# A change to a kernel

A Trainium2 kernel in raw Bass. Each change is traced through the code before it is run; then its result is given, and at the end why.

## The inputs

From the reference program:

~~~python
kernel_name = 'mk_seq_postln_d1_jaxref_r8_d91f28'
~~~

The reference program's inputs, by name, type and shape:

~~~text
L0_attn_x: float32 [8, 512, 256]
L0_attn_w_qkv: float32 [256, 768]
L0_attn_w_out: float32 [256, 256]
L0_ffn_gate_w: float32 [16, 256]
L0_ffn_gate_b: float32 [16]
L0_ffn_w1: float32 [16, 176, 256]
L0_ffn_b1: float32 [16, 176]
L0_ffn_w2: float32 [16, 256, 176]
L0_ffn_b2: float32 [16, 256]
L0_ffn_w3: float32 [16, 176, 256]
L0_ffn_b3: float32 [16, 176]
L0_ffn_ws1: float32 [352, 256]
L0_ffn_bs1: float32 [352]
L0_ffn_ws2: float32 [256, 352]
L0_ffn_bs2: float32 [256]
L0_ffn_ws3: float32 [352, 256]
L0_ffn_bs3: float32 [352]
~~~

## The kernel

This version passes the check below. Parts that the changes do not touch are left out, as marked.

~~~python
from contextlib import ExitStack
import numpy as np
import concourse.bass as bass
from concourse import mybir
P = 128
B, S, D = 8, 512, 256
HEADS, HD = 16, 16
E, H, HS, TOP_K = 16, 176, 352, 6
KD = D // P
QT = S // P
GH = 4
NG = HEADS // GH
SUBS = 8
STACK = 6 * HD
SHIFT_ROWS = 3
Q_BLOCKS = (0, 0, 0, 1, 1, 2)
K_BLOCKS = (0, 1, 2, 0, 1, 0)
# ... lines 18 to 46 left out
ST_BANKS, SM_BANKS = 2, 3
assert SF % ST_BANKS == 0
SCORE_FILLS = (
    [(3, (h,)) for h in range(4)] + [(2, (h,)) for h in range(4)] + [(1, (0, 1)), (1, (2, 3)), (0, (0, 1, 2, 3))]
)
FILLS_OF_SUB = [
    [2, 1, 2, 2, 0, 2, 0, 2],
    [2, 1, 2, 1, 1, 2, 0, 2],
    [2, 1, 2, 1, 1, 2, 0, 2],
# ... lines 56 to 62 stand in the diff
}
REST_AT = {(0, 2): 0, (0, 3): 1, (0, 6): 2, (0, 7): 3}
PARTS_AT = {(0, 3): 0, (0, 4): 1, (0, 7): 2, (1, 0): 3}
SUM_AT = {(1, 4): 0, (1, 6): 1}
STATS_AT = {(1, 5): 0, (1, 6): 1}
INVERSE_AT = (1, 7)
NORMALIZE_AT = {(2, 1): 0, (2, 2): 1}
ROUTE_AT = {(3, 1): 0, (3, 2): 1, (3, 4): 2, (3, 5): 3, (3, 6): 4}
SOFTMAX_AT = (3, 2)
# ... lines 72 to 81 left out
MAXIMA_AHEAD = [
    [1, 2, 2, 1, 2, 2, 0, 0],
    [1, 1, 2, 0, 2, 2, 0, 0],
    [1, 2, 2, 1, 1, 2, 0, 2],
    [1, 2, 2, 1, 1, 2, 0, 0],
]
PROBS_AHEAD = [
    [2, 2, 2, 2, 1, 2, 1, 2],
    [2, 2, 2, 2, 1, 2, 1, 2],
# ... lines 91 to 100 stand in the diff
SCATTERS_AT.update({(1, s): 1 for s in (2, 3, 4, 5)})
SCATTERS_AT.update({(2, s): 1 for s in (0, 1, 2, 3, 6, 7)})
SCATTERS_AT.update({(3, s): 2 if s in (2, 4, 6) else 1 for s in range(SUBS)})
RANK_AT = (0, 0)
ROWS_TILE = 1
FIRST_W_AT = {(0, 4): 0, (1, 0): 1, (1, 4): 2, (2, 0): 3, (2, 4): 4, (3, 0): 5}
EPILOGUE_AT = {2: "t0", 3: "t1", 5: "p0", 6: "p1", 9: "x0", 10: "x1", 12: "r", 15: "d"}
INVERSE_TILE, NORMALIZE_TILE, SOFTMAX_TILE, STORE_X1_TILE, RANK_TILE = 7, 8, 13, 11, 16
TABLE_TILES, FIRST_W_BEHIND_TABLES = (17, 18, 20), 17
# ... lines 110 to 124 left out
def key_of(stage, g=None):
    return [k for k in MISC if MISC[k] == stage and g in (None, k[0])][0]
def has(b, g, stage):
    first, last = isinstance(b, int) and b == 0, isinstance(b, int) and b == B - 1
    if first and stage in BATCH_BEFORE:
        return False
    return not (last and (stage in NEXT_BATCH or (stage == "m" and g == NG - 1)))
MISC_FIRST = [k for k in MISC if has(0, k[0], MISC[k])]
def fill_of(n, b=1):
    return n % 2, (b - 1) * (len(MISC) // 2) + (n + 1) // 2
def fill_no(b, key):
    if isinstance(b, int) and b == 0:
        return fill_of(len(PROLOGUE) + MISC_FIRST.index(key) + 1)
    keys = list(MISC)
    if isinstance(b, int) and b == B - 1:
        keys = [k for k in keys if has(b, k[0], MISC[k])]
    return fill_of(len(PROLOGUE) + len(MISC_FIRST) + keys.index(key) + 1, b)
FILLS_BEFORE_EPILOGUE = (
    len(PROLOGUE) + len(MISC_FIRST) + (B - 2) * len(MISC) + len([k for k in MISC if has(B - 1, k[0], MISC[k])])
)
assert len(MISC) % 2 == 0
def epilogue_fill(stage):
    return fill_of(FILLS_BEFORE_EPILOGUE + EPILOGUE.index(stage) + 1)
def postln_layer(nc, xT, x, wqk, wv, wo, gw, gb, ws, we, b13, b2s, out):
# ... lines 149 to 154 left out
    def sem(name):
        return ctx.enter_context(nc.semaphore(name))
    def sb(name, shape, dt=fp32, where=ctx):
        return where.enter_context(nc.sbuf_tensor(name, shape, dt))
    def sa(name, shape, dt=fp32):
        return sb(name, shape, dt, phase_a)
    with ctx:
# ... lines 162 to 182 left out
        stack_q, stack_k = [None, None], [None, None]
        stack_q[0] = sa("stack_q0", [P, HEADS, S], bf16)
        stack_k[0] = sa("stack_k0", [P, HEADS, S], bf16)
        parts = [[sa(f"{n}_{p}", [P, 2, S], bf16) for p in ("h", "m", "l")] for n in ("q", "k")]
        rest = sa("rest", [P, 2, S])
# ... lines 188 to 191 left out
        stack_q[1] = sa("stack_q1", [P, HEADS, S], bf16)
        stack_k[1] = sa("stack_k1", [P, HEADS, S], bf16)
        probs = [sa(f"probs{kt}", [P, GH, S - P * kt]) for kt in range(QT)]
        values = [sa(f"values{n}", [P, QT, HEADS, 32]) for n in range(2)]
# ... lines 196 to 222 left out
        before = sa("before", [P, P], bf16)
# ... lines 224 to 271 left out
        x1T_late = [sb(f"x1T_late{n}", [P, 2, KD, HT_TOK], f32r) for n in range(HALVES - HC1 - 2)]
        fin_stats = sb("fin_stats", [P, HALVES, HALF, 6])
        fin_mv = sb("fin_mv", [P, HALVES, HALF, 2])
        fin_var = sb("fin_var", [P, HALVES, HALF])
        fin_rstd = sb("fin_rstd", [P, HALVES, HALF])
        fin_shift = sb("fin_shift", [P, HALVES, HALF])
        psum = ctx.enter_context(nc.psum_tensor("psum", [P, 8, S], fp32))
        st = [psum[:, n, :] for n in range(ST_BANKS)]
        sm = [psum[:, n, :] for n in (2, 4, 5)]
        ov = psum[:, 6, :]
        shared = [psum[:, n, :] for n in (3, 7)]
        shared_late = [psum[:, n, :] for n in (6, 7)]
        PROLOGUE_BANKS = [psum[:, n, :] for n in (0, 1, 2, 3, 6, 7)]
        uv_ps = [psum[:, n, :] for n in range(2)]
        y_ps = [psum[:, 4 + n, :] for n in range(2)]
        xt_ps = [psum[:, n, :] for n in (2, 6)]
        ht_ps = [psum[:, n, :] for n in (3, 7)]
        tables_ps = psum[:, 3, :]
        wqk_loaded = sem("wqk_loaded")
        w_loaded = sem("w_loaded")
        gw_loaded = sem("gw_loaded")
        xT_loaded = sem("xT_loaded")
        xres_loaded = sem("xres_loaded")
        cleared = sem("cleared")
        ones_set = sem("ones_set")
        consts = sem("consts")
        w_hi_done = sem("w_hi_done")
        w_lo_done = sem("w_lo_done")
        xT_hi_done = sem("xT_hi_done")
        xT_lo_done = sem("xT_lo_done")
        misc_full = [sem(f"misc_full{n}") for n in range(2)]
        misc_free = [sem(f"misc_free{n}") for n in range(2)]
# ... lines 304 to 310 stand in the diff
        shift_loaded = sem("shift_loaded")
        st_full = sem("st_full")
        exp_done = sem("exp_done")
        mask_done = sem("mask_done")
        pv_done = sem("pv_done")
        attn_T_done = sem("attn_T_done")
        rows_full = sem("rows_full")
        rows_used = sem("rows_used")
        recip_done = sem("recip_done")
# ... lines 320 to 397 left out
            body(0, True, False)
            with eng.Fori(0, BLOCKS // UNROLL - 2) as turn:
                body(UNROLL * turn + UNROLL, False, False)
            body(BLOCKS - UNROLL, False, True)
        @block.sync
        def _(sp):
            sp.dma_start(wqk_raw, wqk).then_inc(wqk_loaded, 16)
            sp.dma_start(xT_raw[:], xT[0]).then_inc(xT_loaded, 16)
            sp.dma_start(wv_raw, wv).then_inc(w_loaded, 16)
# ... lines 407 to 421 stand in the diff
                    sp.dma_start(
                        stack_q[par][STACK + j:STACK + j + 1, GH * g:GH * g + GH, :], shift_parts[gpar][j][:]
                    ).then_inc(shift_loaded, 16)
            def iteration(b, par):
                last = isinstance(b, int) and b == LAST
                first = isinstance(b, int) and b == 0
                if not last:
                    sp.wait_ge(xT_lo_done, b + 2)
                    sp.dma_start(xT_raw[:], xT[b + 2]).then_inc(xT_loaded, 16)
# ... lines 431 to 433 left out
                if not last:
                    if not first:
                        sp.wait_ge(st_full, SF * NG * b)
                    load_stack(b + 1, 1 - par, 0)
                load_shift(4 * b + 1, par, 1, 1)
                if last:
                    load_w(3)
                if not last:
                    load_stack(b + 1, 1 - par, 1)
                load_shift(4 * b + 2, par, 0, 2)
# ... lines 444 to 449 left out
                load_shift(4 * b + 3, par, 1, 3)
# ... lines 451 to 453 left out
                if not first:
                    store_x1(b - 1, 1 - par)
                if not last:
                    load_shift(4 * b + 4, 1 - par, 0, 0)
# ... lines 458 to 463 left out
                if i >= 2:
                    sp.wait_ge(wt_lo, i - 1)
                if i < ST:
                    sp.dma_start(w_raw[i % 2][:, 0:6 * P], ws[i]).then_inc(wt_loaded[i % 2], 16)
                else:
                    sp.dma_start(w_raw[i % 2][:], we[W_ORDER[i - ST]]).then_inc(wt_loaded[i % 2], 16)
            def load_x1T(hc, buf, loaded):
                sp.wait_ge(x1_stored, STORED * (hc // 2 + 2))
# ... lines 472 to 478 stand in the diff
                load_w(1)
                load_x1T(0, X1T[0], x1T_loaded[0])
                load_x1T(1, X1T[1], x1T_loaded[1])
            def store_pads():
                sp.wait_ge(pad_rows_done, 1)
                for e in range(0, E, 4):
                    rows = nc.values_load_multi_w_load_instructions(
                        pad_rows[0:1, e:e + 4], engines=[mybir.EngineType.SP], min_val=0, max_val=UNUSED_ROW,
# ... lines 487 to 514 left out
            def load_final(i):
                rows = slice(i * HT_TOK, i * HT_TOK + HT_TOK)
                for dst, src in ((fin_x, x1_d), (fin_z, z_d)):
                    sp.dma_start(dst[i][:], src[rows].rearrange("(q p) d -> p q d", p=P)).then_inc(fin_loaded[i], 16)
            def store_final(k):
                i = FINAL_ORDER[k]
                sp.wait_ge(fin_done, k + 1)
                sp.dma_start(out[i // 2, :, 2 * (i % 2):2 * (i % 2) + 2, :], fin_x[i][:]).then_inc(out_stored, 16)
            table = tables[:].rearrange("o q j -> o (q j)")
# ... lines 524 to 539 stand in the diff
            sp.wait_ge(small_loaded, 32)
            late = T_ALL + P - HC1 * HT_TOK
            sp.dma_start(z_d[HC1 * HT_TOK:T_ALL + P].rearrange("(q p) d -> p q d", p=P),
                         b2_rows[:].unsqueeze(1).to_broadcast([P, late // P, D])).then_inc(z_set, 16)
            sp.dma_start(x1_d[T_ALL:T_ALL + P], b2_rows[:]).then_inc(z_set, 16)
            sp.wait_ge(cleared, CLEARED)
            sp.wait_ge(consts, CONSTS)
            sp.dma_start(xs_d[UNUSED_ROW:UNUSED_ROW + P, :], pad_block[:]).then_inc(pad_stored, 16)
            for b in range(B):
# ... lines 549 to 553 left out
            for n, buf in enumerate(x1T_late):
# ... lines 555 to 563 left out
        def _(pe):
            def fill(no, banks=shared):
                bank, count = no
                pe.wait_ge(misc_free[bank], count - 1)
                return banks[bank], misc_full[bank]
            def three_pass(dst, lhs, rhs):
                n = 0
                for k in range(KD):
                    for a, b in PARTS3:
                        last = nc.tensor.matmul(dst, lhs(a, k), rhs(b, k), start=n == 0, stop=n == 3 * KD - 1)
                        n += 1
                return last
            def scores_for_max(G, par, g, f):
                n = FILLS * G + f
                bank = n % SM_BANKS
# ... lines 579 to 582 left out
                for i, h in enumerate(heads):
                    head = GH * g + h
                    dst = sm[bank][:, i * width:(i + 1) * width]
                    nc.tensor.matmul(dst, stack_q[par][0:STACK, head, qt * P:qt * P + P],
                                     stack_k[par][0:STACK, head, 0:width], start=True, stop=False)
                    last = nc.tensor.matmul(dst[:, width - P:width], ident_bf[:], causal[:], start=False, stop=True)
                last.then_inc(sm_full, 1)
            def scores(G, par, g, s):
                for f in PROB_FILLS_OF_SUB[s]:
                    kt, heads = PROB_FILLS[f]
                    n = SF * G + f
                    if not (isinstance(n, int) and n < ST_BANKS):
                        pe.wait_ge(exp_done, n - (ST_BANKS - 1))
                    width = S - kt * P
                    for i, h in enumerate(heads):
                        head = GH * g + h
                        last = nc.tensor.matmul(st[f % ST_BANKS][:, i * width:(i + 1) * width],
                                                stack_k[par][0:STACK + SHIFT_ROWS, head, kt * P:kt * P + P],
                                                stack_q[par][0:STACK + SHIFT_ROWS, head, kt * P:S],
                                                start=True, stop=True)
                    last.then_inc(st_full, 1)
            def attend(G, par, g, kt):
                if kt == 0 and not (isinstance(G, int) and G == 0):
                    pe.wait_ge(rows_used, G)
                pe.wait_ge(mask_done, 4 * G + (kt + 1))
                for j in range(GH):
                    last = nc.tensor.matmul(ov[32 * j:32 * j + 32, kt * P:S], values[par][:, kt, GH * g + j, :],
# ... lines 610 to 612 left out
            def project_qk(misc, full, nb, tile):
                if tile == 0:
                    pe.wait_ge(xT_lo_done, nb + 1)
                three_pass(misc, lambda a, k: WQK[a][:, k, tile, :], lambda b, k: XT[b][:, k, :]).then_inc(
                    full, 1)
            def project_v(misc, full, f):
                for j in range(2):
                    qt = 2 * f + j
                    last = three_pass(misc[:, j * D:j * D + D], lambda a, k: XT[a][:, k, qt * P:qt * P + P],
                                      lambda b, k: WV[b][:, k, :])
                last.then_inc(full, 1)
            def transpose_max(misc, full, G, gpar):
                pe.wait_ge(sm_free, FILLS * G + FILLS)
                nc.tensor.transpose(misc[0:E, 0:P], rowmax[gpar][:].rearrange("p h q -> p (h q)"), ident[:]).then_inc(
# ... lines 627 to 632 left out
            def transpose_rows(misc, full, src, k):
                for qt in range(QT):
                    last = nc.tensor.transpose(misc[:, qt * P:qt * P + P], src[:, qt, k * P:k * P + P], ident[:])
                last.then_inc(full, 1)
            def project_out(misc, full, t, f):
                pe.wait_ge(t_lo_done, 4 * t + 2)
                for j in range(2):
                    qt = 2 * f + j
                    last = three_pass(misc[:, j * D:j * D + D],
# ... lines 642 to 644 left out
            def route(misc, full, t):
                pe.wait_ge(t_lo_done, 4 * t + 4)
                for qt in range(QT):
                    dst = misc[:, 2 * E * qt:2 * E * qt + 2 * E]
                    for k in range(KD):
                        nc.tensor.matmul(dst, t_hi[:, k, qt * P:qt * P + P], GW[:, k, :], start=k == 0, stop=False)
                    for k in range(KD):
                        last = nc.tensor.matmul(dst[:, 0:E], t_lo[:, k, qt * P:qt * P + P], GW[:, k, 0:E],
                                                start=False, stop=k == KD - 1)
                last.then_inc(full, 1)
            def rank(misc, full, t):
                pe.wait_ge(router_step, STEPS_R * (t + 1))
                nc.tensor.matmul(misc[:, 0:QT * E], before[:], chosen[:].rearrange("p q e -> p (q e)"), start=True,
                                 stop=False, skip_group_check=True)
                for qt in range(QT):
                    if qt < QT - 1:
                        nc.tensor.matmul(misc[:, (qt + 1) * E:QT * E], ones_bf[:],
                                         chosen[:, qt, :].unsqueeze(1).to_broadcast([P, QT - 1 - qt, E]),
                                         start=False, stop=False, skip_group_check=True)
                    last = nc.tensor.matmul(misc[:, QT * E:QT * E + E], ones_bf[:], chosen[:, qt, :], start=False,
                                            stop=qt == QT - 1, skip_group_check=True)
                last.then_inc(full, 1)
            def misc_stage(b, g, stage, bank, tp=0):
                misc, full = bank
                if stage in QK:
                    project_qk(misc, full, b + 1, QK.index(stage))
                elif stage[0] == "v":
                    project_v(misc, full, int(stage[1]))
                elif stage == "m":
                    transpose_max(misc, full, 4 * b + (g + 1), (g + 1) % 2)
                elif stage[0] == "t":
                    if stage == "t0":
                        pe.wait_ge(rows_used, NG * b)
                    transpose_rows(misc, full, attn, int(stage[1]))
                elif stage[0] == "p":
                    project_out(misc, full, b - 1, int(stage[1]))
                elif stage[0] == "x":
                    if stage == "x0":
                        pe.wait_ge(x1_done, 2 * b)
                    transpose_rows(misc, full, x1p[tp], int(stage[1]))
                elif stage == "r":
                    route(misc, full, b - 1)
                else:
                    rank(misc, full, b - 1)
            def iteration(b, par):
# ... lines 690 to 696 stand in the diff
                        for step in PE_ORDER[g][s]:
                            if step == "P":
# ... lines 699 to 705 stand in the diff
                                if s in ATTEND_AT:
                                    attend(G - 1, par if g else 1 - par, (g - 1) % NG, ATTEND_AT[s])
                                if s == ROWS_AT:
                                    transpose_out(G - 1)
                            if step == "A" and s == ATTEND_FIRST_AT:
                                attend(G, par, g, 0)
                            if step == "M" and stage and has(b, g, stage):
                                misc_stage(b, g, stage, fill(fill_no(b, (g, s))), 1 - par)
            pe.wait_ge(consts, CONSTS)
            for _ in range(WARM_UP):
                nc.tensor.matmul(ov[:, 0:P], ident[:], ident[:], start=True, stop=True)
            for n, stage in enumerate(PROLOGUE[:-1]):
                if stage in ("q0", "v0"):
# ... lines 719 to 725 stand in the diff
                    if (G, f) == (1, 1):
                        for bank in range(2):
                            pe.wait_ge(misc_free[bank], 3)
                        transpose_max(*fill(fill_of(len(PROLOGUE))), 0, 0)
            pe.wait_ge(ones_set, 2)
            pe.wait_ge(w_lo_done, 4)
            for b in range(B):
                iteration(b, b % 2)
            def epilogue(t):
# ... lines 735 to 758 left out
            def shared_down(T):
# ... lines 760 to 765 left out
                for j in range(HALF):
                    for m, (a, b) in enumerate(PARTS3):
# ... lines 768 to 821 left out
            def blocks(j0, first, last):
# ... lines 823 to 855 left out
            by_blocks(pe, blocks)
# ... lines 857 to 869 left out
        def _(act):
            def copy(dst, src, scale=1.0):
                return nc.scalar.activation(dst, src, ACT.Copy, scale=scale)
            def probabilities(G, fills):
                for f in fills:
# ... lines 875 to 877 left out
                    if not (isinstance(G, int) and G == 0):
# ... lines 879 to 882 left out
            def split_w(i):
# ... lines 884 to 901 left out
                if i < ST:
                    copy(W[0][:, i], w_raw[i % 2][:, 0:6 * P].rearrange("p (s n) -> p s n", s=6)).then_inc(wt_hi, 1)
                else:
                    if i == ST:
                        act.wait_ge(mask_set, 3)
                    copy(w_all[:, e, 0, 0:W2_AT], w_raw[i % 2][:, 0:W2_AT])
                    copy(w_all[:, e, 0, W2_AT:W_COLS], w_raw[i % 2][:, W2_AT:W_COLS], row_mask[:, 0:1]).then_inc(
                        wt_hi, 1)
            def split_x(nb):
                act.wait_ge(xT_loaded, 16 * (nb + 1))
                copy(XT[0][:], xT_raw[:]).then_inc(xT_hi_done, 1)
            def transposed(misc, k):
                copy(t_hi[:, k, :], misc)
                return copy(t_raw[:, k, :], misc)
            def misc_stage(b, g, stage, no, misc=None):
                t = b - 1
                if stage in ("p0", "p1", "r", "d"):
                    return
                bank, count = no
                act.wait_ge(misc_full[bank], count)
                if misc is None:
# ... lines 923 to 935 stand in the diff
                    dst = values[(b + 1) % 2 if isinstance(b, int) else g][:, 2 * f:2 * f + 2, :, 0:HD]
                    copy(dst, misc.rearrange("p (q h d) -> p q h d", q=2, h=HEADS)).then_inc(misc_free[bank], 1)
                elif stage == "m":
                    G = 4 * b + (g + 1)
                    if not (isinstance(G, int) and G == 0):
                        act.wait_ge(shift_step, 3 * G)
                    if not (isinstance(G, int) and G < 2):
                        act.wait_ge(shift_loaded, 48 * (G - 1))
                    copy(shift_parts[(g + 1) % 2][0][:], misc[0:E, 0:P], -1.0)
                    copy(shift[:], misc[0:E, 0:P], -1.0).then_inc(misc_free[bank], 1)
                elif stage[0] == "t":
                    k = int(stage[1])
                    if k == 0:
                        act.wait_ge(x1_stored, STORED * (t + 1))
                    transposed(misc, k).then_inc(misc_free[bank], 1)
                elif stage[0] == "x":
                    k = int(stage[1])
                    act.wait_ge(t_lo_done, 4 * t + (k + 1))
# ... lines 954 to 960 stand in the diff
                    act.wait_ge(recip_done, G)
                copy(attn_T[:], ov).then_inc(attn_T_done, 1)
            def router_softmax(t):
                act.wait_ge(router_step, STEPS_R * t + 3)
                nc.scalar.activation(expo[:], logits[:], ACT.Exp).then_inc(router_exp, 1)
            def iteration(b, par):
                whole = isinstance(b, int)
                for g in range(NG):
                    G = 4 * b + g
                    for s in range(SUBS):
# ... lines 971 to 974 left out
                        if stage and has(b, g, stage):
                            misc_stage(b, 1 - par if stage[0] == "v" else g, stage, fill_no(b, (g, s)))
# ... lines 977 to 986 left out
            copy(WQK[0][:].rearrange("p k t m -> p (k t m)"), wqk_raw).then_inc(w_hi_done, 1)
            split_x(0)
            act.wait_ge(w_loaded, 32)
            copy(WV[0][:].rearrange("p k n -> p (k n)"), wv_raw).then_inc(w_hi_done, 1)
            copy(WO[0][:].rearrange("p k n -> p (k n)"), wo_raw).then_inc(w_hi_done, 1)
            act.wait_ge(gw_loaded, 32)
            copy(GW[:, :, 0:E], gw_raw[:]).then_inc(w_hi_done, 1)
            for n, stage in enumerate(PROLOGUE[:-1]):
                misc_stage(-1, 0, stage, fill_of(n + 1), PROLOGUE_BANKS[n])
            split_x(1)
            misc_stage(-1, 3, "m", fill_of(len(PROLOGUE)))
# ... lines 998 to 1015 left out
            def high(T):
# ... lines 1017 to 1019 left out
                copy(h_hi[T % 2][:], hidden[T % 2][:]).then_inc(h_hi_done, 1)
            def high_x(j0, k, early):
# ... lines 1022 to 1024 left out
                copy(xb_hi[k % 2][:], xt_ps[k % 2][:, 0:D].rearrange("p (d t) -> p d t", d=KD)).then_inc(x_hi_done, 1)
            def high_h(j0, k, early):
# ... lines 1027 to 1031 left out
                copy(hb_hi[k % 2][0:HK], ht_ps[k % 2][0:HK, 0:D].rearrange("p (d t) -> p d t", d=KD)).then_inc(
# ... lines 1033 to 1038 left out
            def weigh(j0, k, early):
# ... lines 1040 to 1046 left out
                nc.scalar.activation(y_sb[k % 4][:], y_ps[k % 2][:, 0:D], ACT.Copy,
                                     scale=combine[:, k:k + 1]).then_inc(y_out, 1)
            def blocks(j0, first, last):
# ... lines 1050 to 1057 left out
            def normalized(m):
                i = FINAL_ORDER[m]
                act.wait_ge(fin_shift_done, m // 2 + 1)
                for q in range(HALF):
                    last = nc.scalar.activation(fin_x[i][:, q, :], fin_x[i][:, q, :], ACT.Identity,
                                                bias=fin_shift[:, m, q:q + 1], scale=fin_rstd[:, m, q:q + 1])
# ... lines 1064 to 1099 left out
            by_blocks(act, blocks)
# ... lines 1101 to 1118 left out
        def _(dve):
            def split_w(i):
                dve.wait_ge(wt_hi, i + 1)
                if i < ST:
                    nc.vector.tensor_tensor(W[1][:, i],
                                            w_raw[i % 2][:, 0:6 * P].rearrange("p (s n) -> p s n", s=6),
                                            W[0][:, i].bitcast(fp32), ALU.subtract).then_inc(wt_lo, 1)
                else:
                    e = W_ORDER[i - ST]
                    nc.vector.tensor_tensor(w_all[:, e, 1, :], w_raw[i % 2][:], w_all[:, e, 0, :].bitcast(fp32),
                                            ALU.subtract).then_inc(wt_lo, 1)
# ... lines 1130 to 1145 left out
            def normalize(buf, done, tiles=range(QT)):
                for qt in tiles:
                    last = nc.vector.tensor_scalar(buf[:, qt, 0:D], buf[:, qt, 0:D], mean_var[:, qt, 0:1],
                                                   rstd[:, qt:qt + 1], ALU.subtract, ALU.mult)
                last.then_inc(done, 1)
            def misc_stage(b, tp, stage, no):
                t = b - 1
                if stage[0] == "p":
                    f = int(stage[1])
                    bank, count = no
                    dve.wait_ge(misc_full[bank], count)
                    if f == 0:
                        dve.wait_ge(xres_loaded, 16 * (t + 1))
                        if not (isinstance(t, int) and t < 2):
                            dve.wait_ge(scattered[tp], (t - tp) * (8 * SCATTERS))
                    nc.vector.tensor_tensor(x1p[tp][:, 2 * f:2 * f + 2, 0:D],
                                            banks_of(b)[bank].rearrange("p (q d) -> p q d", q=2),
                                            x_res[:, 2 * f:2 * f + 2, :], ALU.add).then_inc(misc_free[bank], 1)
            def attn_stats(b, tp, f, no):
                dve.wait_ge(misc_free[no[0]], no[1])
                layer_norm_stats(x1p[tp], f, ln_step, 4 * (b - 1))
            def banks_of(b):
                return shared_late if isinstance(b, int) and b == B else shared
# ... lines 1169 to 1175 stand in the diff
                    xT_lo_done, 1)
            def split_shift(G, gpar, no, step):
                high, mid, low = shift_parts[gpar]
                if step == 0:
                    dve.wait_ge(misc_free[no[0]], no[1])
                    nc.vector.tensor_tensor(shift_rest[:], shift[:], high[:], ALU.subtract).then_inc(shift_step, 1)
                elif step == 1:
                    dve.wait_ge(shift_step, 3 * G + 1)
                    nc.vector.tensor_copy(mid[:], shift_rest[:]).then_inc(shift_step, 1)
                else:
                    dve.wait_ge(shift_step, 3 * G + 2)
                    nc.vector.tensor_tensor(low[:], shift_rest[:], mid[:], ALU.subtract).then_inc(shift_step, 1)
            def rows_recip(G):
                dve.wait_ge(rows_full, G + 1)
                rows = ov.rearrange("p (q h c) -> p q h c", q=QT, h=GH)
                nc.vector.reciprocal(recip[:], rows[:, :, :, HD]).then_inc(recip_done, 1)
            def norm_rows(G, g):
                dve.wait_ge(recip_done, G + 1)
                rows = ov.rearrange("p (q h c) -> p q h c", q=QT, h=GH)
                dst = attn[:, :, g * GH * HD:(g + 1) * GH * HD]
                nc.vector.tensor_tensor(dst.rearrange("p q (h d) -> p q h d", h=GH), rows[:, :, :, 0:HD],
                                        recip[:].unsqueeze(3).to_broadcast([P, QT, GH, HD]),
                                        ALU.mult).then_inc(rows_used, 1)
            def route(t, tp, no, part):
                base = STEPS_R * t
                if part == 0:
# ... lines 1202 to 1205 left out
                    nc.vector.tensor_tensor(logits[:], rows[:, :, 0:E], logit_lo[:], ALU.add).then_inc(
                        misc_free[no[0]], 1)
                elif part == 1:
                    dve.wait_ge(misc_free[no[0]], no[1])
                    nc.vector.reduce_max(top[:], logits[:], AX.X).then_inc(router_step, 1)
                    dve.wait_ge(router_step, base + 2)
                    nc.vector.tensor_tensor(logits[:], logits[:], top[:].unsqueeze(2).to_broadcast([P, QT, E]),
                                            ALU.subtract).then_inc(router_step, 1)
                elif part == 2:
# ... lines 1215 to 1221 left out
                elif part == 3:
# ... lines 1223 to 1231 left out
                else:
# ... lines 1233 to 1238 left out
                    if not (isinstance(t, int) and t < 2):
# ... lines 1240 to 1245 left out
            def rank(t, tp, no):
                bank, count = no
                full = banks_of(t + 1)[bank]
                dve.wait_ge(misc_full[bank], count)
# ... lines 1250 to 1252 left out
                nc.vector.tensor_tensor(carry[:], full[:, QT * E:QT * E + E], carry[:], ALU.add).then_inc(
                    misc_free[bank], 1)
# ... lines 1255 to 1261 left out
                nc.vector.tensor_scalar(index[tp][:].rearrange("p (q k) -> p q k", q=QT), top_place[:, :, 0:TOP_K],
                                        1.0, None, ALU.subtract).then_inc(index_done, 1)
            def expert_rows(no):
                dve.wait_ge(misc_free[no[0]], no[1])
                nc.vector.tensor_scalar(pad_rows[:], carry[0:1, :], 1.0, None, ALU.subtract).then_inc(pad_rows_done, 1)
# ... lines 1267 to 1298 left out
            def iteration(b, par):
                whole = isinstance(b, int)
                for g in range(NG):
                    G = 4 * b + g
                    for s in range(SUBS):
# ... lines 1304 to 1306 left out
                        if shifts:
                            split_shift(G + 1, (g + 1) % 2, fill_no(b, key_of("m", g)), 2 * SHIFT_AT[g, s])
# ... lines 1309 to 1312 left out
                        if shifts and SHIFT_AT[g, s] == 0:
                            split_shift(G + 1, (g + 1) % 2, fill_no(b, key_of("m", g)), 1)
                        if s == RECIP_AT and not first_group:
                            rows_recip(G - 1)
                        if (g, s) == RANK_AT and not (whole and b < 2):
                            rank(b - 2, par, fill_no(b - 1, key_of("d")))
                        if not (whole and b == 0):
                            if (g, s) in SUM_AT:
                                stage = f"p{SUM_AT[g, s]}"
                                misc_stage(b, 1 - par, stage, fill_no(b, key_of(stage)))
                            if (g, s) in STATS_AT:
                                f = STATS_AT[g, s]
                                attn_stats(b, 1 - par, f, fill_no(b, key_of(f"p{f}")))
                            if (g, s) in NORMALIZE_AT:
                                f = NORMALIZE_AT[g, s]
                                dve.wait_ge(rstd_step, 2 * b)
                                normalize(x1p[1 - par], x1_done, (2 * f, 2 * f + 1))
                            if (g, s) in ROUTE_AT:
                                route(b - 1, 1 - par, fill_no(b, key_of("r")), ROUTE_AT[g, s])
# ... lines 1332 to 1335 left out
                        if (g, s) in REST_AT and not (whole and b == LAST):
                            tile = REST_AT[g, s]
                            rest_of(b + 1, tile, fill_no(b, key_of(QK[tile])))
                        if (g, s) == LOW_X_AT and not (whole and b == LAST):
                            low_x_of(b + 2)
            def epilogue(t):
                if t == 0:
                    rank(LAST - 1, 1 - LAST % 2, fill_no(LAST, key_of("d")))
# ... lines 1344 to 1355 left out
                if stage == "r":
                    for part in range(2):
                        route(LAST, LAST % 2, no, part)
                if t == SOFTMAX_TILE:
                    for part in range(2, 5):
                        route(LAST, LAST % 2, no, part)
# ... lines 1362 to 1369 left out
            def ones(n):
                rows = stack_k[n][STACK:STACK + SHIFT_ROWS, :, :].rearrange("p h t -> p (h t)").bitcast(fp32)
# ... lines 1372 to 1378 left out
            for n, ((hi, lo), raw, names) in enumerate(
# ... lines 1380 to 1382 left out
                nc.vector.tensor_tensor(lo[:].rearrange(names), raw, hi[:].bitcast(fp32).rearrange(names),
                                        ALU.subtract).then_inc(w_lo_done, 1)
                if n == 0:
                    dve.wait_ge(xT_hi_done, 1)
                    nc.vector.tensor_tensor(XT[1][:], xT_raw[:], XT[0][:].bitcast(fp32), ALU.subtract).then_inc(
                        xT_lo_done, 1)
            dve.wait_ge(w_hi_done, 4)
            nc.vector.tensor_tensor(GW[:, :, E:2 * E], gw_raw[:], GW[:, :, 0:E].bitcast(fp32),
                                    ALU.subtract).then_inc(w_lo_done, 1)
# ... lines 1392 to 1398 stand in the diff
            nc.vector.tensor_tensor(row_mask[:], scan_ones[:, 0:1], ident[:, BIAS_AT + 1:BIAS_AT + 2],
                                    ALU.subtract).then_inc(mask_set, 1)
            dve.wait_ge(mask_set, 2)
            nc.vector.tensor_tensor(row_mask[:], row_mask[:], ident[:, BIAS_AT + 3:BIAS_AT + 4],
                                    ALU.subtract).then_inc(mask_set, 1)
            ones(1)
            for G in range(2):
                for f in range(FILLS):
                    maxima(G, G, f, G)
                    if G == 1 and f in (2, 3, 4):
                        split_shift(0, 0, fill_of(len(PROLOGUE)), f - 2)
# ... lines 1410 to 1417 left out
            def low(T):
                dve.wait_ge(h_hi_done, T + 1)
                nc.vector.tensor_tensor(h_lo[T % 2][:], hidden[T % 2][:], h_hi[T % 2][:].bitcast(fp32),
                                        ALU.subtract).then_inc(h_lo_done, 1)
# ... lines 1422 to 1427 left out
            def low_x(j0, k, early):
                dve.wait_ge(x_hi_done, j0 + (k + 1))
                nc.vector.tensor_tensor(xb_lo[k % 2][:], xt_ps[k % 2][:, 0:D].rearrange("p (d t) -> p d t", d=KD),
                                        xb_hi[k % 2][:].bitcast(fp32), ALU.subtract).then_inc(x_lo_done, 1)
            def low_h(j0, k):
                dve.wait_ge(hb_hi_done, j0 + (k + 1))
                nc.vector.tensor_tensor(hb_lo[k % 2][0:HK], ht_ps[k % 2][0:HK, 0:D].rearrange("p (d t) -> p d t", d=KD),
                                        hb_hi[k % 2][0:HK].bitcast(fp32), ALU.subtract).then_inc(hb_lo_done, 1)
# ... lines 1436 to 1445 left out
            def blocks(j0, first, last):
# ... lines 1447 to 1494 left out
            by_blocks(dve, blocks)
# ... lines 1496 to 1513 left out
        def _(pool):
# ... lines 1515 to 1520 left out
            def split_x(nb):
                pool.wait_ge(xT_hi_done, nb + 1)
                nc.gpsimd.tensor_tensor(XT[1][:], xT_raw[:], XT[0][:].bitcast(fp32), ALU.subtract).then_inc(
                    xT_lo_done, 1)
            def misc_stage(b, g, stage, no):
                t = b - 1
                if stage[0] in "tx":
                    k = int(stage[1])
                    pool.wait_ge(misc_free[no[0]], no[1])
# ... lines 1530 to 1538 stand in the diff
                pool.wait_ge(ready, 4 * c + 4)
                settle(pool, passed_pool)
                nc.gpsimd.tensor_scalar(var_eps[:, tiles], mean_var[:, tiles, 1], EPS, None, ALU.add).then_inc(
                    step, 1)
                pool.wait_ge(step, 2 * c + 1)
                nc.gpsimd.tensor_tensor(rstd[:, tiles], var_eps[:, tiles], half_neg[:, tiles], ALU.pow).then_inc(
                    step, 1)
            def iteration(b, par):
                whole = isinstance(b, int)
                for g in range(NG):
                    G = 4 * b + g
                    for s in range(SUBS):
# ... lines 1551 to 1555 left out
                        if stage and has(b, g, stage):
                            misc_stage(b, g, stage, fill_no(b, (g, s)))
                        if (g, s) in PARTS_AT and not (whole and b == LAST):
                            last_part(b + 1, PARTS_AT[g, s])
                        if (g, s) in SCATTERS_AT and not (whole and b < 2):
                            done = sum(SCATTERS_AT[k] for k in SCATTERS_AT if k < (g, s))
                            for n in range(done, done + SCATTERS_AT[g, s]):
                                scatter(b - 2, par, n)
# ... lines 1564 to 1574 left out
            for n in range(2):
                nc.gpsimd.memset(values[n][:, :, :, HD:32], 0.0).then_inc(cleared, 1)
# ... lines 1577 to 1586 left out
            for n in range(2):
                nc.gpsimd.memset(values[n][:, :, :, HD:HD + 1], 1.0).then_inc(consts, 1)
# ... lines 1589 to 1613 left out
            def low(T):
                pool.wait_ge(h_hi_done, T + 1)
                nc.gpsimd.tensor_tensor(h_lo[T % 2][:], hidden[T % 2][:], h_hi[T % 2][:].bitcast(fp32),
                                        ALU.subtract).then_inc(h_lo_done, 1)
# ... lines 1618 to 1641 left out
            def blocks(j0, first, last):
# ... lines 1643 to 1655 left out
            by_blocks(pool, blocks)
# ... lines 1657 to 1665 left out
                    low(T)
                if m == 0:
                    final_sum(0)
                    final_sum(1)
                if m >= 2 and m % 2 == 0:
                    final_inverse((m - 2) // 2)
                if m + 2 < HALVES:
                    final_sum(m + 2)
            final_inverse(HALVES // 2 - 1)
# ... lines 1675 to 1682 stand in the diff
    padded = np.zeros((ST * P, D), np.float32)
    for n, (w, bias) in enumerate((("L0_ffn_ws1", "L0_ffn_bs1"), ("L0_ffn_ws3", "L0_ffn_bs3"))):
        padded[0:HS] = f[w]
        ws[:, :, 2 * n:2 * n + 2, :] = padded.reshape(ST, P, KD, P).transpose(0, 3, 2, 1)
        column = np.zeros(ST * P, np.float32)
        column[0:HS] = f[bias]
        b13[:, n, :] = column.reshape(ST, P).T
    padded[0:HS] = f["L0_ffn_ws2"].T
    ws[:, :, 4:6, :] = padded.reshape(ST, P, KD, P)
    we = np.zeros((E, P, W_COLS), np.float32)
    for n, name in enumerate(("L0_ffn_w1", "L0_ffn_w3")):
        w = f[name].transpose(0, 2, 1).reshape(E, KD, P, H)
        for k in range(KD):
            we[:, :, k * UP + n * H:k * UP + n * H + H] = w[:, k]
    w2 = f["L0_ffn_w2"].transpose(0, 2, 1).reshape(E, KD, HK, D)
# ... lines 1698 to 1703 left out
    return {
        "xT": np.concatenate([x, x[:1]]).reshape(B + 1, S, KD, P).transpose(0, 3, 2, 1),
        "x": x.reshape(B, QT, P, D).transpose(0, 2, 1, 3),
        "wqk": wqk,
        "wv": wv,
        "wo": f["L0_attn_w_out"].reshape(KD, P, D).transpose(1, 0, 2).reshape(P, KD * D),
        "gw": f["L0_ffn_gate_w"].T.reshape(KD, P, E).transpose(1, 0, 2),
# ... lines 1711 to 1716 left out
def kernel(**inputs):
# ... lines 1718 to 1728 left out
    return np.ascontiguousarray(got.transpose(0, 2, 1, 3)).reshape(B, S, D)
~~~

## The check

Each version is built for the chip and then run in the instruction-level simulator with its race detector on. The run must end, and the outputs must be finite and agree with the reference within bounds. A version can fail by a data race, a semaphore race, a deadlock, NaN or inf, wrong values, a read of memory that it has not written, or a refusal by the build. The simulator fills memory that was never written with NaN and refuses most reads of bytes that still belong to an earlier tile.

## Change 1, to the kernel above

~~~diff
--- before.py
+++ after.py
@@ -56,7 +56,7 @@
     [2, 1, 2, 1, 1, 2, 1, 1],
 ]
 MISC = {
-    (0, 0): "m", (0, 1): "q0", (0, 2): "q1", (0, 3): "v0", (0, 4): "v1", (0, 5): "k0", (0, 6): "k1", (0, 7): "t0",
+    (0, 0): "m", (0, 1): "q0", (0, 2): "k0", (0, 3): "v0", (0, 4): "v1", (0, 5): "q1", (0, 6): "k1", (0, 7): "t0",
     (1, 1): "t1", (1, 2): "m", (1, 4): "p0", (1, 5): "p1",
     (2, 1): "m", (2, 4): "x0", (2, 5): "x1",
     (3, 0): "m", (3, 1): "r", (3, 7): "d",
@@ -91,10 +91,10 @@
     [1, 2, 1, 2, 1, 2, 1, 2],
     [2, 0, 2, 0, 1, 2, 1, 2],
 ]
-NEXT_BATCH = ("q0", "q1", "k0", "k1", "v0", "v1")
+NEXT_BATCH = ("q0", "k0", "q1", "k1", "v0", "v1")
 QK = NEXT_BATCH[:4]
 BATCH_BEFORE = ("t0", "t1", "p0", "p1", "x0", "x1", "r", "d")
-PROLOGUE = ["q0", "q1", "k0", "k1", "v0", "v1", "m"]
+PROLOGUE = ["q0", "k0", "q1", "k1", "v0", "v1", "m"]
 EPILOGUE = list(BATCH_BEFORE)
 WARM_UP = 9
 SCATTERS_AT = {(0, 1): 1, (0, 4): 1, (0, 6): 1}
@@ -304,7 +304,7 @@
         rest_done = sem("rest_done")
         part_m_done = sem("part_m_done")
         part_l_done = sem("part_l_done")
-        stack_loaded = sem("stack_loaded")
+        stack_loaded = [sem(f"stack_loaded{n}") for n in range(2)]
         sm_full = sem("sm_full")
         sm_free = sem("sm_free")
         shift_step = sem("shift_step")
@@ -407,15 +407,20 @@
             sp.dma_start(wo_raw, wo).then_inc(w_loaded, 16)
             sp.dma_start(gw_raw[:], gw).then_inc(gw_loaded, 16)
             sp.dma_start(gate_b[:], gb).then_inc(gw_loaded, 16)
-            def load_stack(nb, par, n):
-                dst, blocks = ((stack_q[par], Q_BLOCKS), (stack_k[par], K_BLOCKS))[n]
-                bank, count = fill_no(nb - 1, key_of(QK[2 * n + 1]))
-                for part, (ready, value) in enumerate(((misc_free[bank], count), (part_m_done, 4 * nb + 2 * n + 2),
-                                                       (part_l_done, 4 * nb + 2 * n + 2))):
+            def load_stack(nb, par, half):
+                stacks = ((stack_q[par], Q_BLOCKS), (stack_k[par], K_BLOCKS))
+                for n, part in ((0, 0), (1, 0), (0, 1), (0, 2), (1, 1), (1, 2)):
+                    tile = 2 * half + n
+                    bank, count = fill_of(tile + 1) if nb == 0 else fill_no(nb - 1, key_of(QK[tile]))
+                    ready, value = ((misc_free[bank], count), (part_m_done, 4 * nb + tile + 1),
+                                    (part_l_done, 4 * nb + tile + 1))[part]
+                    dst, blocks = stacks[n]
                     sp.wait_ge(ready, value)
                     for j in range(len(blocks)):
                         if blocks[j] == part:
-                            sp.dma_start(dst[j:STACK:STACK // HD, :, :], parts[n][part][:]).then_inc(stack_loaded, 16)
+                            sp.dma_start(
+                                dst[j:STACK:STACK // HD, half * HEADS // 2:(half + 1) * HEADS // 2, :],
+                                parts[n][part][:, half, :]).then_inc(stack_loaded[half], 16)
             def load_shift(G, par, gpar, g):
                 sp.wait_ge(shift_step, 3 * G + 3)
                 for j in range(SHIFT_ROWS):
@@ -472,7 +477,8 @@
                 sp.dma_start(buf[:].rearrange("p n k t -> p (n k) t").bitcast(fp32), x1T_of(hc)).then_inc(loaded, 16)
             def load_first_chunk():
                 sp.wait_ge(part_l_done, 4 * B)
-                sp.wait_ge(stack_loaded, 192 * B)
+                for half in range(2):
+                    sp.wait_ge(stack_loaded[half], 192 * B)
                 sp.wait_ge(xT_lo_done, B + 1)
                 sp.wait_ge(st_full, SF * NG * LAST + 1)
                 load_w(0)
@@ -524,16 +530,8 @@
             sp.sem_inc(x1_stored, STORED)
             sp.dma_start(bias[:], b13).then_inc(small_loaded, 16)
             sp.dma_start(b2_rows[:], b2s).then_inc(small_loaded, 16)
-            for n, (dst, blocks) in enumerate(((stack_q[0], Q_BLOCKS), (stack_k[0], K_BLOCKS))):
-                for bank in range(2):
-                    sp.wait_ge(misc_free[bank], n + 1)
-                for part, ready in enumerate((None, part_m_done, part_l_done)):
-                    if ready:
-                        sp.wait_ge(ready, 2 * n + 2)
-                    for j in range(6):
-                        if blocks[j] == part:
-                            sp.dma_start(dst[j:STACK:STACK // HD, :, :], parts[n][part][:]).then_inc(
-                                stack_loaded, 16)
+            for half in range(2):
+                load_stack(0, 0, half)
             sp.wait_ge(xT_lo_done, 1)
             sp.dma_start(xT_raw[:], xT[1]).then_inc(xT_loaded, 16)
             load_shift(0, 0, 0, 0)
@@ -690,7 +688,9 @@
                 whole = isinstance(b, int)
                 for g in range(NG):
                     G = 4 * b + g
-                    pe.wait_ge(stack_loaded, 192 * (b + 1))
+                    pe.wait_ge(stack_loaded[g // 2], 192 * (b + 1))
+                    if g == 0:
+                        pe.wait_ge(stack_loaded[1], 192 * (b + 1))
                     pe.wait_ge(shift_loaded, 48 * (G + 1))
                     for s in range(SUBS):
                         stage = MISC.get((g, s))
@@ -699,7 +699,7 @@
                                 scores(G, par, g, s)
                             if step in "FG" and not (whole and 4 * b + g + 2 >= NG * B):
                                 if g == 2 and s == 0 and step == "F":
-                                    pe.wait_ge(stack_loaded, 192 * (b + 2))
+                                    pe.wait_ge(stack_loaded[0], 192 * (b + 2))
                                 for f in fills_of(g, s)[:1] if step == "F" else fills_of(g, s)[1:]:
                                     scores_for_max(G + 2, par if g < 2 else 1 - par, (g + 2) % NG, f)
                             if step == "A" and not (whole and b == 0 and g == 0):
@@ -719,7 +719,7 @@
                     pe.wait_ge(w_hi_done, 1 if stage == "q0" else 2)
                     pe.wait_ge(w_lo_done, 1 if stage == "q0" else 2)
                 misc_stage(-1, 3, stage, (PROLOGUE_BANKS[n], misc_full[(n + 1) % 2]))
-            pe.wait_ge(stack_loaded, 192)
+            pe.wait_ge(stack_loaded[0], 192)
             for G in range(2):
                 for f in range(FILLS):
                     scores_for_max(G, 0, G, f)
@@ -923,13 +923,13 @@
                     misc = shared[bank]
                 if stage in QK:
                     tile = QK.index(stage)
-                    scale = 0.25 if tile < 2 else 1.0
+                    scale = 0.25 if tile % 2 == 0 else 1.0
                     m = 4 * (b + 1) + tile
-                    if tile == 0 and not (isinstance(b, int) and b == -1):
-                        act.wait_ge(stack_loaded, 192 * (b + 1))
+                    if tile % 2 == 0 and not (isinstance(b, int) and b == -1):
+                        act.wait_ge(stack_loaded[tile // 2], 192 * (b + 1))
                     if not (isinstance(m, int) and m < 2):
                         act.wait_ge(part_l_done, m - 1)
-                    copy(parts[tile // 2][0][:, tile % 2, :], misc, scale)
+                    copy(parts[tile % 2][0][:, tile // 2, :], misc, scale)
                     copy(rest[:, tile % 2, :], misc, scale).then_inc(misc_free[bank], 1)
                 elif stage[0] == "v":
                     f = int(stage[1])
@@ -954,7 +954,7 @@
                     transposed(misc, k).then_inc(misc_free[bank], 1)
             def middle_part(nb, tile):
                 act.wait_ge(rest_done, 4 * nb + (tile + 1))
-                copy(parts[tile // 2][1][:, tile % 2, :], rest[:, tile % 2, :]).then_inc(part_m_done, 1)
+                copy(parts[tile % 2][1][:, tile // 2, :], rest[:, tile % 2, :]).then_inc(part_m_done, 1)
             def read_attn(G):
                 act.wait_ge(pv_done, 4 * G + 4)
                 if not (isinstance(G, int) and G == 0):
@@ -1169,7 +1169,7 @@
             def rest_of(nb, tile, no):
                 dve.wait_ge(misc_free[no[0]], no[1])
                 nc.vector.tensor_tensor(rest[:, tile % 2, :], rest[:, tile % 2, :],
-                                        parts[tile // 2][0][:, tile % 2, :], ALU.subtract).then_inc(rest_done, 1)
+                                        parts[tile % 2][0][:, tile // 2, :], ALU.subtract).then_inc(rest_done, 1)
             def low_x_of(nb):
                 dve.wait_ge(xT_hi_done, nb + 1)
                 nc.vector.tensor_tensor(XT[1][:], xT_raw[:], XT[0][:].bitcast(fp32), ALU.subtract).then_inc(
@@ -1392,7 +1392,7 @@
             for tile in range(4):
                 rest_of(0, tile, fill_of(tile + 1))
                 dve.wait_ge(rest_done, tile + 1)
-                nc.vector.tensor_copy(parts[tile // 2][1][:, tile % 2, :], rest[:, tile % 2, :]).then_inc(
+                nc.vector.tensor_copy(parts[tile % 2][1][:, tile // 2, :], rest[:, tile % 2, :]).then_inc(
                     part_m_done, 1)
             dve.wait_ge(consts, CONSTS)
             dve.wait_ge(mask_set, 1)
@@ -1530,9 +1530,9 @@
                     nc.gpsimd.tensor_tensor(t_lo[:, k, :], t_raw[:, k, :], t_hi[:, k, :].bitcast(fp32),
                                             ALU.subtract).then_inc(t_lo_done, 1)
             def last_part(nb, tile):
-                part, half = parts[tile // 2], tile % 2
+                part, half = parts[tile % 2], tile // 2
                 pool.wait_ge(part_m_done, 4 * nb + (tile + 1))
-                nc.gpsimd.tensor_tensor(part[2][:, half, :], rest[:, half, :], part[1][:, half, :],
+                nc.gpsimd.tensor_tensor(part[2][:, half, :], rest[:, tile % 2, :], part[1][:, half, :],
                                         ALU.subtract).then_inc(part_l_done, 1)
             def inverse_std(ready, step, c):
                 tiles = slice(0, QT)
@@ -1675,8 +1675,8 @@
 def laid_out(i):
     f = {k: np.asarray(v) for k, v in i.items()}
     x = f["L0_attn_x"]
-    wqkv = f["L0_attn_w_qkv"].reshape(KD, P, 3, HEADS // 2, 2, HD)
-    wqk = wqkv[:, :, 0:2].transpose(1, 0, 2, 4, 5, 3).reshape(P, KD * 4 * P)
+    wqkv = f["L0_attn_w_qkv"].reshape(KD, P, 3, 2, HEADS // 2, HD)
+    wqk = wqkv[:, :, 0:2].transpose(1, 0, 3, 2, 5, 4).reshape(P, KD * 4 * P)
     wv = f["L0_attn_w_qkv"].reshape(KD, P, 3, D)[:, :, 2].transpose(1, 0, 2).reshape(P, KD * D)
     ws = np.zeros((ST, P, 6, P), np.float32)
     b13 = np.zeros((P, 2, ST), np.float32)
~~~

### Trace

1. Hunks in order.
   - MISC: (0,2) becomes k0 and (0,5) becomes q1.
   - NEXT_BATCH and PROLOGUE: the order becomes q0, k0, q1, k1, and `QK` follows it.
   - `stack_loaded` becomes two semaphores.
   - `load_stack(nb, par, half)`: both Q and K stacks are loaded for 8 heads, with per-tile waits.
   - `load_first_chunk` waits for both semaphores.
   - The SP prologue calls `load_stack(0, 0, half)` twice.
   - PE iteration: waits on `stack_loaded[g // 2]`, and on `[1]` at g == 0. At g == 2 the lookahead waits for `[0]`, and the prologue waits for `[0]`.
   - ACT: scale by `tile % 2`, `parts[tile % 2][0][:, tile // 2, :]`, and a wait at tiles 0 and 2.
   - `middle_part`, `rest_of`, the DVE prologue copy and `last_part`: the same reindexing.
   - Host: `wqk` is laid out as half, then q/k.

2. Weight layout. The reshape gives (KD, P, 3, 2, 8, HD). After `[:, :, 0:2]` and transpose(1,0,3,2,5,4) the axes are (P, KD, half, qk, hd, a). So tile = 2*half + qk, and column m = hd*8 + a belongs to natural head 8*half + a. QK = (q0, k0, q1, k1) gives tiles 0..3 in that order. `scale = 0.25 if tile % 2 == 0` scales tiles 0 and 2, which are the queries. The size stays KD*4*128 = 1024 columns.

3. Does the DMA place heads properly? `dst[j:STACK:STACK // HD, ...]` has STACK = 96 and step 6, hence 16 partitions. `half * HEADS // 2` evaluates left to right as 0 and 8; the end is 8 and 16. The destination is [16, 8, 512] and the source `parts[n][part][:, half, :]` is [128, 512]. Flat order: source row hd*8 + a goes to hd, head 8*half + a. Element counts are 65536 on both sides. A rank mismatch is already used by `load_shift`, whose destination is [1, 4, 512] while ACT fills the first of the shift parts from `misc[0:E, 0:P]`, a 16 by 128 block. Partition stepping stays in dim 0. V and attention output use natural heads, so the numbering agrees.

4. Are six blocks loaded for each stack? Q_BLOCKS has parts 0 three times, 1 twice and 2 once; K_BLOCKS the same counts. The six (n, part) pairs in the loop are all distinct and cover everything: 12 DMAs, 12*16 = 192 per half and batch. That matches every `192 * (...)` threshold.

5. Are sources ready? For nb = 0, tiles 0..3 use `fill_of(1..4)`: (1,1), (0,1), (1,2), (0,2). ACT increments `misc_free` on the rest copy, after its copy into part 0, for PROLOGUE entries 1..4. For half 0 the SP waits are misc_free[1]>=1, misc_free[0]>=1, part_m>=1, part_l>=1, part_m>=2, part_l>=2. For half 1 they are counts 2, then 3 and 4. For nb = 4, half 1, n = 1: tile 3, `fill_no(3, (0,6))`, part_m and part_l at 20, the sixteen earlier tiles plus four. Each wait names the right producer.

6. The `rest` buffer has two slots, `tile % 2`. Tile m may overwrite the slot when `act.wait_ge(part_l_done, m - 1)` holds, so tile m-2 has finished its last part. `last_part` now reads `rest[:, tile % 2, :]` but writes `part[2][:, half, :]` with half = tile // 2. For tile 1 (k0): rest slot 1, parts[1] half 0. For tile 2 (q1): rest slot 0, parts[0] half 1. ACT, DVE and Pool agree on all four tiles, and the DVE prologue copy uses the same expression.

7. Can new parts overwrite bytes that old DMAs still read? Batch b writes half 0 at tiles 0 and 1, after ACT waits `stack_loaded[0] >= 192*(b+1)` at tile 0. It writes half 1 at tiles 2 and 3 after the same wait on `[1]`. The middle part is written by ACT later, after `rest_done`. The low part is written by Pool after `part_m_done`. All are downstream of that half's wait, including b = 0, where the threshold 192 covers the prologue loads. Closed by `if tile % 2 == 0 and not (...)`.

8. Can increments of two batches meet one threshold? The Trainium skill warns that DMAs in flight sharing a semaphore may fill a count early. The first half-0 DMA of batch b+1 waits for misc_free of tile 0 in batch b, which ACT raises only after `stack_loaded[0] >= 192*(b+1)`. All old half-0 DMAs have therefore landed first. Half 1 is the same through tile 2. The split semaphore matters: half 0 of b+1 is not mixed with half 1. PE waits repeated at g = 1 or 3 ask for values already reached at g = 0.

9. Destination reuse. Both stacks [1-par] are now written by the first call, whereas the K stack was formerly written by the second. Is the wait strong enough? `sp.wait_ge(st_full, SF * NG * b)` means that every score fill of groups 0..4b-1 is complete. Those include all reads of stack_q and stack_k of batch b-1. The max scores of group 4b-1 are issued in g = 1 of batch b-1, before those final fills, and matmuls complete in program order. For b = 0 the stacks [1] have no score reader. `ones(1)` and `load_shift` touch rows from 96 up, while the load touches rows 0..95. Any staging of weights there precedes the first iteration's fills because PE waits `w_lo_done, 4`.

10. PE reads. The prologue max scores take G = 0 and 1, heads 0..7, which need half 0 only. Iteration g = 0 reads heads 0..3 for scores and group 2, heads 8..11, for maxima: it waits for both halves. g = 1 adds heads 12..15, already covered. At g = 2, maxima for group 0 of batch b+1 need heads 0..3, and g = 3 needs heads 4..7: both are half 0, and the wait is `stack_loaded[0] >= 192*(b+2)`. Half 1 of b+1 may still be in flight then, writing heads 8..15 in disjoint bytes. The next iteration's g = 0 waits for `[1]` before touching them. In the last batch `4 * b + g + 2 >= NG * B` removes the g = 2 lookahead, so no threshold above 192*B occurs.

11. Does anything cycle? Batch b: PE fills q0 at (0,1), k0 at (0,2); DVE takes rest tiles 0 and 1 at (0,2) and (0,3); Pool takes parts at (0,3) and (0,4). ACT at (0,5) needs tile 0's last part; (0,6) needs tile 1's. DVE then serves tiles 2 and 3 at (0,6) and (0,7), and Pool at (0,7) and (1,0). Each consumer follows its producer's slot. SP's first call needs tiles 0 and 1 only; the second needs tiles 2 and 3, in the old places around `load_shift`. ACT's new wait at tile 2 asks for half 1 of the present batch, which PE already required at g = 0. In the prologue the six fills have their own banks, so half 1 can complete while PE starts maxima.

12. Phase end. `load_first_chunk` needs part_l_done 4*B and 192*B on each semaphore, exactly the totals from nb = 0..B-1. The last projection stage stays k1 at (0,6), so an unseen wait that releases XT by the last QK stage would keep its place. The unseen Pool prologue calls of `last_part` take tile numbers, whose meaning is consistent here.

13. Weighing. No fault is found in values, reuse, counts or progress. The riskiest access is the lookahead max score for batch b+1 while half 1 is still being loaded. It closes by `pe.wait_ge(stack_loaded[0], 192 * (b + 2))`, with `stack_loaded[1]` waited for at the next g == 0. The forecast is a pass; what remains is the omitted lines.

Verdict before the run: it passes the check (chance of passing: 92 in 100).

### Result

The version failed with a data race.

~~~text
PsumBankConflict: PSUM bank conflict (core 0): PE WRITE(psum) and the earlier Activation READ(psum) both use PSUM bank 2, partitions 0-31, and nothing orders them: the earlier instruction is Activation instruction #11 and engine PE is only synchronized with Activation instructions through #9.
Prior Instruction I-8251 : ACT Activation out=[dt.float32@rest_set:[[1024, 128], [1, 512]]] in=[dt.float32@psum_set+1024:[[4096, 128], [1, 512]], 0, 0.25, 0] func=ActivationFunctionType.Copy  update:S[misc_free1]++1
Current Instruction I-1108 :  PE Matmult wait:S[stack_loaded0]>=192 out=[dt.float32@psum_set+1024:[[4096, 128], [1, 512]]] in=[dt.bfloat16@stack_k0_set:[[8192, 96], [1, 512]], dt.bfloat16@stack_q0_set+384:[[8192, 96], [1, 128]]] start_tensor_calc=True stop_tensor_calc=False tile_size=(128, 128) tile_position=(0, 0) 
~~~

## Trying a fix

PE's first maximum-score matmul writes PSUM bank 2 while Activation instruction #11, the `rest` copy of a query tile (scale 0.25, `misc_free1`), still reads it; PE is synchronized only through #9. `PROLOGUE_BANKS[2]`, now holding q1, is bank 2, and so is `sm[0]`. Step 11's claim that the six fills' own banks let maxima start early misses that overlap. The old wait for all stacks implied that tiles 0 to 3 had been copied. `pe.wait_ge(stack_loaded[0], 192)` implies only tiles 0 and 1. With q1 and `sm[0]` both in bank 2, a repair must order PE behind q1's second copy: `fill_of(3)` is `(1, 2)`, hence `misc_free[1]` at 2. Waiting there keeps the split loads. Banks 4 and 5 hold no prologue tile; the existing waits for 3 cover banks 3, 6 and 7 before transposed maxima and the iterations.

~~~diff
--- before.py
+++ after.py
@@ -721,4 +721,5 @@
                 misc_stage(-1, 3, stage, (PROLOGUE_BANKS[n], misc_full[(n + 1) % 2]))
             pe.wait_ge(stack_loaded[0], 192)
+            pe.wait_ge(misc_free[1], 2)
             for G in range(2):
                 for f in range(FILLS):
~~~

Count 2 on `misc_free[1]` is raised by q1's `rest` copy, the last read of bank 2 before the maxima. The third increment, from v0, follows on the same engine, so it cannot race with this wait. ACT reaches q1 after Pool's first low part and needs no maximum score, so no cycle forms. The remaining risk is another ordering that the former full-stack wait gave, likely in a left-out line; it seems small. Chance of passing: 88 in 100.

The patched version passed the check.

The run confirms that the race is gone and that no second fault shows in the check; the patched version was not run on a chip. The wait cures the fault: it asks for q1's copy out of bank 2 and no more. It gives up starting the maxima before that copy, an overlap that the shared bank rules out, and keeps the split stack loads. The calls of `last_part` in Pool's prologue are left out, so the argument that no cycle forms rests on them and on the run, which ended.

## Why change 1 failed

The first maximum-score matmul needs two orders: its operands must have landed, and the last reader of the PSUM bank it writes must have finished. Before the change, the SP prologue waited for both `misc_free` semaphores at 1 and then at 2 before its loads, so the single `pe.wait_ge(stack_loaded, 192)` gave both orders.

The missing order is real on a chip. The Trainium skill's PSUM page says a TensorE write and a ScalarE read of one bank and quadrant at the same time raise `PSUM_COLLISION`; a write that comes first also destroys q1. Whether the timing would meet it was not run.

The trace in hindsight. Step 11 went wrong: "the six fills have their own banks, so half 1 can complete while PE starts maxima." The six prologue fills do have banks distinct from one another. It was assumed without checking that the maxima use none of them, though `sm` and `PROLOGUE_BANKS` are both printed.

Step 10 accepted the narrower prologue wait with "need half 0 only" by looking only at the stack operands the matmuls read. It did not ask what the old wait on all four tiles also protected in the PSUM bank they write. Step 13 therefore ranked a lookahead read as the riskiest access and missed this write; its finding of no fault in reuse is false for bank 2.

The semaphore values in steps 4, 5 and 8 hold: twelve DMAs make 192 for each half, and `fill_of(3)` is (1, 2), the count that the patched version waits for.

To carry over. When a wait is split so that a matmul starts after fewer producers, list the PSUM bank it writes as well as the operands it reads, and check that the last use of that bank by another engine, in the quadrants the matmul writes, is still covered. Recheck any bank list indexed by a stage order that the change permutes.
